# A change to a kernel

A Trainium2 kernel in raw Bass. Each change is traced through the code before it is run; then its result is given, and at the end why.

## The inputs

The reference program's inputs, by name, type and shape:

~~~text
x: float32 [4, 512, 512]
ctx_512: float32 [4, 512, 128]
L0_xattn_W0: float32 [8, 128, 64]
L0_xattn_a_self0: float32 [8, 64]
L0_xattn_a_neigh0: float32 [8, 64]
L0_xattn_b0: float32 [8, 64]
L0_xattn_W1: float32 [8, 512, 64]
L0_xattn_a_self1: float32 [8, 64]
L0_xattn_a_neigh1: float32 [8, 64]
L0_xattn_b1: float32 [8, 64]
L0_ffn_gate_w: float32 [8, 512]
L0_ffn_gate_proj: float32 [8, 352, 512]
L0_ffn_up_proj: float32 [8, 352, 512]
L0_ffn_down_proj: float32 [8, 512, 352]
L1_xattn_W_k: float32 [128, 128]
L1_xattn_b_k: float32 [128]
L1_xattn_ln_gamma: float32 [512]
L1_xattn_ln_beta: float32 [512]
L1_ffn_w_gate: float32 [512, 2048]
L1_ffn_w_up: float32 [512, 2048]
L1_ffn_w_down: float32 [2048, 512]
~~~

## The kernel

This version passes the check below. Parts that the changes do not touch are left out, as marked.

~~~python
from contextlib import ExitStack
import concourse.bass as bass
from concourse import mybir
F32 = mybir.dt.float32
F32R = mybir.dt.float32r
BF16 = mybir.dt.bfloat16
I32 = mybir.dt.int32
ALU = mybir.AluOpType
ACT = mybir.ActivationFunctionType
AX = mybir.AxisListType
P = 128
B, N, D = 4, 512, 512
T = B * N // P
TB = N // P
DC = D // P
CTX = 128
H, FO = 8, 64
E, FE = 8, 352
RE = -(-FE // P)
I = 2048
Q, RQ = I // (4 * P), 4
UNITS = Q * B
ORDER = [(b, (q - b) % Q) for b in range(B) for q in range(Q)]
# ... lines 24 to 30 stand in the diff
SLOPE = 0.2
MASK = 1e10
GAP_MIN = 65536.0
# ... lines 34 to 40 left out
def load_expert(sp, rt, dram, e, gate_up=True, down=True):
    at = slice(e, e + 1) if isinstance(e, int) else bass.ds(e, 1)
    for d in range(DC if gate_up else 0):
# ... lines 44 to 50 left out
        self.eng, self.sem, self.n = eng, sem, 0
# ... lines 52 to 59 left out
class Norm:
    def __init__(self, tag, sb, sem, X, ident, negh, banks, buffers=2, order=None, xn=None):
        self.order = order or [t % len(banks) for t in range(T)]
# ... lines 63 to 113 left out
    def dve_norm(self, eng, t):
# ... lines 115 to 118 left out
        eng.tensor_scalar(self.xn[:, t % self.nb, :], self.X[:, t, :], self.mv[:, t, 0:1], self.rstd[:, t:t + 1],
                          ALU.subtract, ALU.mult).then_inc(self.xn_ready, 1)
# ... lines 121 to 123 left out
        before = [n for n in range(t) if self.order[n] == self.order[t]]
# ... lines 125 to 129 left out
    def act_hi(self, eng, t, hi):
        eng.wait_ge(self.turned, t + 1)
        eng.copy(hi, self.bank(t).rearrange("p (d n) -> p d n", d=DC)).then_inc(self.hi_done, 1)
    def dve_lo(self, eng, t, hi, lo):
        eng.wait_ge(self.hi_done, t + 1)
        eng.tensor_tensor(lo, self.bank(t).rearrange("p (d n) -> p d n", d=DC), hi.bitcast(F32),
                          ALU.subtract).then_inc(self.lo_done, 1)
class Logits:
    XN, BANKS = 8, 3
    def __init__(self, sb, sem, outer, dram, x_t, turn_banks, GS, LT):
        self.dram, self.rt, self.X, self.ident, self.negh = dram, outer["route"], outer["X"], outer["ident"], outer["negh"]
# ... lines 141 to 209 left out
    def act_copy(self, act, t):
        out, bank = self.turned_tile(act, t)
        act.copy(out, bank).then_inc(self.x_copied[t // TB], 1)
# ... lines 213 to 231 left out
class Rank:
# ... lines 233 to 310 left out
    def dve_choose(self, chain, c):
# ... lines 312 to 321 left out
        dve.tensor_tensor(lg[:, s, :], lg[:, s, :], self.lmax[:, s].unsqueeze(2).broadcast_to([P, TB, E]),
                          ALU.subtract).then_inc(self.shifted, 1)
# ... lines 324 to 366 left out
        for k, at in ((0, self.low), (1, self.high)):
# ... lines 368 to 371 left out
        for at in (self.low, self.high):
            ins = dve.tensor_tensor(at[:, :, :], at[:, :, :], self.tw[:, :, :], ALU.mult)
        link(ins)
        for k, at in ((0, self.low), (1, self.high)):
# ... lines 376 to 395 left out
        link(dve.tensor_scalar(self.rt["slot"][:, :], self.pos2[:, :, :].rearrange("p t k -> p (t k)"), -1.0, None,
                               ALU.add))
        dve.tensor_scalar(self.at2[:, 0, :], self.rt["slot"][:, :], 7, None, ALU.arith_shift_right)
        link(dve.tensor_scalar(self.at2[:, 1, :], self.rt["slot"][:, :], P - 1, None, ALU.bitwise_and))
# ... lines 400 to 446 left out
def gather_rows(pool, rt, ident, g, b, got, index_ready):
    at = slice(g, g + 1) if isinstance(g, int) else bass.ds(g, 1)
    pool.tensor_copy(rt["index"][b][:, :], rt["token"][:, at]).then_inc(index_ready, 1)
# ... lines 450 to 453 left out
def route_again(nc, outer, dram):
    with ExitStack() as ctx:
        sems = []
        def sb(name, shape, dt=F32):
            return ctx.enter_context(nc.sbuf_tensor("rl_" + name, shape, dt))
        def sem(name):
            sems.append(nc.alloc_semaphore(name="rl_" + name))
            return sems[-1]
# ... lines 462 to 516 left out
def gat_rows(nc, outer, dram):
    X, ident, negh, flag = outer["X"], outer["ident"], outer["negh"], outer["flag"]
    with ExitStack() as ctx:
        def sb(name, shape, dt=F32):
            return ctx.enter_context(nc.sbuf_tensor("g_" + name, shape, dt))
        sems = []
        def sem(name):
            sems.append(nc.alloc_semaphore(name="ga_" + name))
            return sems[-1]
# ... lines 526 to 531 left out
        w_hi = sb("w_hi", [P, 1 + DC, D], F32R)
        w_lo = sb("w_lo", [P, 1 + DC, D], F32R)
# ... lines 534 to 539 left out
        first = sb("first", [P, P], F32R)
# ... lines 541 to 543 left out
        place = sb("place", [P, T], I32)
# ... lines 545 to 592 left out
        with nc.Block() as block:
# ... lines 594 to 742 left out
            def _(act):
                def ctx_hi(b):
                    act.wait_ge(ld_c[b], 16)
                    act.copy(c_hi[:, b, :], c_raw[:, b, :]).then_inc(c_hi_done, 1)
# ... lines 747 to 753 left out
                def hidden_hi(j):
# ... lines 755 to 758 left out
                    act.copy(h_hi[:, b % 2, fc, :], hbuf[:, j % 3, :]).then_inc(h_hi_done, 1)
# ... lines 760 to 777 left out
                def w1_hi(d):
                    act.copy(w_hi[:, 1 + d, :], w_raw[:, 1 + d, :]).then_inc(w_hi_done, 1)
                act.wait_ge(ld_w0, 16)
                act.copy(w_hi[:, 0, :], w_raw[:, 0, :]).then_inc(w_hi_done, 1)
                ctx_hi(0)
                act.wait_ge(first_made, 2)
                act.copy(first[:, :], first_raw[:, :]).then_inc(first_ready, 1)
# ... lines 785 to 796 left out
                act.copy(b1_hi[:, :], b1_row[:, :]).then_inc(b1_hi_done, 1)
# ... lines 798 to 829 left out
            def _(dve):
# ... lines 831 to 839 left out
                def args_of(b):
# ... lines 841 to 847 left out
                    dve.tensor_tensor(place[:, s], place[:, s], place_tile[:, s], ALU.add).then_inc(place_made, 1)
                def ctx_lo(b):
                    dve.wait_ge(c_hi_done, b + 1)
                    dve.tensor_tensor(c_lo[:, b, :], c_raw[:, b, :], c_hi[:, b, :].bitcast(F32),
                                      ALU.subtract).then_inc(c_lo_done, 1)
# ... lines 853 to 864 left out
                def hidden_lo(j):
                    b, fc = divmod(j, DC)
                    dve.wait_ge(h_hi_done, j + 1)
                    dve.tensor_tensor(h_lo[:, b % 2, fc, :], hbuf[:, j % 3, :], h_hi[:, b % 2, fc, :].bitcast(F32),
                                      ALU.subtract).then_inc(h_lo_done, 1)
# ... lines 870 to 893 left out
                def w1_lo(d):
                    dve.wait_ge(w_hi_done, d + 2)
                    dve.tensor_tensor(w_lo[:, 1 + d, :], w_raw[:, 1 + d, :], w_hi[:, 1 + d, :].bitcast(F32),
                                      ALU.subtract).then_inc(w1_lo_done, 1)
                rank.dve_const(chain)
                dve.wait_ge(w_hi_done, 1)
                dve.tensor_tensor(w_lo[:, 0, :], w_raw[:, 0, :], w_hi[:, 0, :].bitcast(F32),
                                  ALU.subtract).then_inc(w0_lo_done, 1)
# ... lines 902 to 917 left out
                dve.tensor_tensor(b1_lo[:, :], b1_row[:, :], b1_hi[:, :].bitcast(F32),
                                  ALU.subtract).then_inc(b1_lo_done, 1)
# ... lines 920 to 990 left out
        self.eng, self.sem, self.per, self.turn, self.n = eng, sem, per, turn, 0
# ... lines 992 to 997 left out
def gat_general(nc, outer, dram):
    X, ident, negh, ps = (outer[k] for k in ("X", "ident", "negh", "ps"))
    with ExitStack() as ctx:
        def sb(name, shape, dt=F32):
            return ctx.enter_context(nc.sbuf_tensor("gg_" + name, shape, dt))
        sems = []
        def sem(name):
            sems.append(nc.alloc_semaphore(name="gg_" + name))
            return sems[-1]
# ... lines 1007 to 1037 left out
        with nc.Block() as block:
# ... lines 1039 to 1060 left out
            def _(pe):
                pe.wait_ge(ld, 16 * 8)
                pe.wait_ge(head_const, 2)
                for layer in range(2):
                    q = L[layer]
                    first, chunks = (0, 1) if layer == 0 else (1, DC)
# ... lines 1067 to 1109 left out
            def _(dve):
# ... lines 1111 to 1118 left out
                for layer in range(2):
                    q = L[layer]
                    src, chunks = (cT, 1) if layer == 0 else (hT, DC)
                    with dve.Fori(0, T) as t:
# ... lines 1123 to 1132 left out
                        dve.sem_inc(q["neigh_ready"], 1)
# ... lines 1134 to 1189 left out
class Units:
    def __init__(self, tag, outer, w, x_hi, x_lo):
        ps = outer["ps"]
        self.w, self.w_hi, self.w_lo, self.x_hi, self.x_lo = [], [], [], x_hi, x_lo
# ... lines 1194 to 1197 left out
        sem = outer["sem"]
        self.store = outer["w_store"].rearrange("t p s (k n) -> t p s k n", k=3)
        self.got_gu, self.got_dn, self.got_last = (
            [sem(f"{tag}{name}{r}") for r in range(RQ)] for name in ("got_gu", "got_dn", "got_last"))
        self.gates, self.products = sem(tag + "gates"), sem(tag + "products")
# ... lines 1203 to 1208 stand in the diff
        return self.GU[(2 * (RQ * n + r) + 1) % 3]
    @staticmethod
    def down_at(n):
        return 0 if n == UNITS - 1 and FIRST[SPLIT[n]] == n else 2
    def acc(self, n, i):
        return self.ACC[(TB * n + i) % 3]
    def add_weights(self, t):
        self.w.append(t)
        self.w_hi.append(t[:, 0])
        self.w_lo.append(t[:, 1])
# ... lines 1219 to 1237 stand in the diff
                pe.wait_ge((self.silu, self.hid_made)[m % 2], m // 2 + 1)
            for d in range(DC):
                w = slice(P * d, P * d + P)
                ins = product3(pe, bank, self.w_hi[r][:, j, w], self.w_lo[r][:, j, w], x_hi[:, d, :], x_lo[:, d, :],
                               d == 0, d == DC - 1)
            ins.then_inc((self.gates, self.products)[j], 1)
# ... lines 1244 to 1253 stand in the diff
            at = slice(P * i, P * i + P)
            for r in range(RQ):
                ins = product3(pe, self.acc(n, i), self.hid_hi[:, r, at], self.hid_lo[:, r, at], self.w_hi[r][:, k, :],
                               self.w_lo[r][:, k, :], r == 0, r == RQ - 1)
            ins.then_inc(self.acc_done, 1)
# ... lines 1259 to 1264 left out
    def dve_hid(self, dve, n, r, sg, out):
        k = RQ * n + r
        dve.wait_ge(self.silu, k + 1)
        dve.wait_ge(self.products, k + 1)
        dve.tensor_tensor(out, sg[:, k % 2, :], self.up_bank(n, r), ALU.mult).then_inc(self.hid_made, 1)
def moe(nc, outer, dram):
    X, ident, ps, sem, rt = (outer[k] for k in ("X", "ident", "ps", "sem", "route"))
    FP = RE * P
    kd = outer["kv"]
    with ExitStack() as ctx:
        def sb(name, shape, dt=F32):
            return ctx.enter_context(nc.sbuf_tensor("m_" + name, shape, dt))
# ... lines 1277 to 1298 left out
        pre, pre_raw = outer["pre"], outer["pre_raw"]
# ... lines 1300 to 1302 left out
        gamma_ld, key_sum, centred, key_scaled = (sem("kv_" + n) for n in ("gamma_ld", "sum", "centred", "scaled"))
        mean = sb("kv_mean", [P, 2])
        pre_ld, pre_kept = ([sem(f"m_pre_{name}{k}") for k in range(n)] for name, n in (("ld", 4), ("kept", 2)))
        pre_hi, pre_lo = sem("m_pre_hi"), sem("m_pre_lo")
        gu_hi, dn_hi, ld_gu, ld_dn = rt["gu_hi"], rt["dn_hi"], rt["ld_gu"], rt["ld_dn"]
        def table(eng, g):
            at = slice(g, g + 1) if isinstance(g, int) else bass.ds(g, 1)
            return eng.value_load(rt["table"][0:1, at], min_val=0, max_val=2 * MORE - 1)
        def number(entry):
            return (entry & (NEXT - 1)).with_bounds(min_val=1, max_val=E)
        def other(entry):
            return bass.ds(entry & 1, 1)
# ... lines 1315 to 1324 stand in the diff
            return first_key[:, part, :] if b == 0 else keys[("hi", "lo")[part]][:, b - 1, :]
        CUT, MAKE, TURN = {29: 0, 30: 1, 31: 2, 32: 3}, {30: 0, 34: 1, 36: 2, 38: 3}, {31: 0, 35: 1, 37: 2}
        def at_key(g, table):
# ... lines 1328 to 1332 left out
        def moe_sync(sp):
            def reload(e1):
                sp.wait_ge(gu_lo, e1 + 1)
                load_expert(sp, rt, dram, e1 + 1, down=False)
                sp.wait_ge(dn_lo, e1 + 1)
                load_expert(sp, rt, dram, e1 + 1, gate_up=False)
            def body(g, j, i):
                k = j % 2
                sp.wait_ge(y_done, g + 2)
                sp.dma_start(rt["y_dram"][(g - 1) * P:g * P, :], y[:, k, :]).then_inc(stored[k], 16)
# ... lines 1343 to 1368 stand in the diff
            sp.dma_start(rt["y_dram"][(REAL - 1) * P:REAL * P, :], y[:, 0, :]).then_inc(stored[0], 16)
        def moe_gpsimd(pool):
            def split_down(e1, at):
# ... lines 1372 to 1384 stand in the diff
                    gather_rows(pool, rt, ident, g + 3, j % 4, got[j % 4], rt["index_ready"])
# ... lines 1386 to 1397 stand in the diff
            last = pool.value_load(rt["last_block"][0:1, 0:1], min_val=FILLED - 1, max_val=REAL - 1)
            for k, count in ((0, 16 * (last >> 1) + 32), (1, 16 * ((last + 1) >> 1) + 16)):
                pool.wait_ge(stored[k], count)
                pool.tensor_tensor(rt["hold"][:, k:k + 1], ident[:, 0:1], ident[:, 0:1], ALU.mult)
            for k in range(2):
                for t in range(TB):
                    j = 2 * t + k
                    pool.indirect_dma_start(out=early["pair"][j], out_offset=None, in_=rt["y_dram"],
                                            in_offset=bass.IndirectOffsetOnAxis(ap=rt["slot"][:, j:j + 1], axis=0)
                                            ).then_inc(early["fetched"][j], 16)
            for n, (t, k) in enumerate(((0, 0), (1, 0), (0, 1), (1, 1), (2, 0), (3, 0))):
# ... lines 1409 to 1416 left out
        def moe_tensor(pe):
            def turn_rows(b, loads):
                pe.wait_ge(got[b], 16 * loads)
# ... lines 1420 to 1446 left out
            def down(g, k, entry):
# ... lines 1448 to 1490 left out
        def moe_scalar(act):
# ... lines 1492 to 1494 left out
            def hidden_hi(g, k):
                act.wait_ge(h_turned, g + 1)
                act.copy(hT_hi[:, k, :, :], HB.rearrange("p (r n) -> p r n", r=RE)).then_inc(h_hi_done, 1)
            def rows_hi(g, k):
                act.wait_ge(x_turned, g + 1)
                act.copy(xT_hi[:, k, :, :], XB.rearrange("p (d n) -> p d n", d=DC)).then_inc(x_hi_done, 1)
            def result(g, k, stores):
                act.wait_ge(down_done, g + 1)
                act.wait_ge(stored[k], 16 * stores)
                act.copy(y[:, k, :], ACC[k]).then_inc(y_done, 1)
            def split(e1, at, ds):
                act.wait_ge(ld_gu, 16 * DC * e1 + 16 * DC)
                for d in ds:
                    act.copy(rt["gu_w_hi"][:, at, d], rt["raw_gu"][:, d].unsqueeze(1)).then_inc(gu_hi, 1)
            def body(g, j, i):
# ... lines 1510 to 1522 left out
                if not is_last(g):
                    rows_hi(g + 1, 1 - k)
# ... lines 1525 to 1536 stand in the diff
                if b >= 1:
                    for k in range(2):
                        act.wait_ge(pre_kept[k], 16 * (CHUNKS // 2))
                    act.wait_ge(kvT_made, b + 1)
                else:
                    act.wait_ge(key_scaled, 1)
                act.copy(key(b, 0)[:, 0:N], kvT(b)).then_inc(kvT_hi_done, 1)
# ... lines 1544 to 1554 stand in the diff
            act.wait_ge(ld_dn, 16 * RE)
            act.copy(rt["dn_w_hi"][:, 0], rt["raw_dn"]).then_inc(dn_hi, 1)
            act_silu(0, 0)
# ... lines 1558 to 1563 left out
        def moe_vector(dve):
            def rows_lo(g, k):
                dve.wait_ge(x_hi_done, g + 1)
                dve.tensor_tensor(xT_lo[:, k, :, :], XB.rearrange("p (d n) -> p d n", d=DC),
                                  xT_hi[:, k, :, :].bitcast(F32), ALU.subtract).then_inc(x_lo_done, 1)
# ... lines 1569 to 1572 left out
            def hidden_lo(g, k):
                dve.wait_ge(h_hi_done, g + 1)
                dve.tensor_tensor(hT_lo[:, k, :, :], HB.rearrange("p (r n) -> p r n", r=RE),
                                  hT_hi[:, k, :, :].bitcast(F32), ALU.subtract).then_inc(h_lo_done, 1)
# ... lines 1577 to 1582 left out
            def make_kvT(b):
                dve.wait_ge(kvT_done, b + 1)
                dve.tensor_scalar(kvT(b), XB, kd["bk"][:, 0:1], None, ALU.add).then_inc(kvT_made, 1)
            def centre_key():
# ... lines 1587 to 1591 left out
                dve.tensor_scalar(kvT(0), kvT(0), mean[:, 1:2], None, ALU.subtract).then_inc(centred, 1)
# ... lines 1593 to 1596 left out
            def kvT_lo(b):
                dve.wait_ge(kvT_hi_done, KEY_ORDER[b])
                dve.tensor_tensor(key(b, 1)[:, 0:N], kvT(b), key(b, 0)[:, 0:N].bitcast(F32), ALU.subtract
                                  ).then_inc(kvT_lo_done, 1)
            def kv_lo(b):
                dve.wait_ge(kv_hi_done, b + 1)
                dve.tensor_tensor(key(b, 1)[:, N:2 * N], XB, key(b, 0)[:, N:2 * N].bitcast(F32), ALU.subtract
                                  ).then_inc(kv_lo_done, 1)
# ... lines 1605 to 1611 stand in the diff
                dve.tensor_tensor(kd["c_lo"][:, s], kd["c_raw"][:, s], kd["c_hi"][:, s].bitcast(F32), ALU.subtract
                                  ).then_inc(kd_lo, 1)
            def split_down(e1, at):
                dve.wait_ge(ld_dn, 16 * RE * e1 + 16 * RE)
                dve.tensor_copy(rt["dn_w_hi"][:, at], rt["raw_dn"].unsqueeze(1)).then_inc(dn_hi, 1)
# ... lines 1617 to 1647 left out
            dve.tensor_tensor(rt["dn_w_lo"][:, 0], rt["raw_dn"], rt["dn_w_hi"][:, 0].bitcast(F32),
                              ALU.subtract).then_inc(dn_lo, 1)
# ... lines 1650 to 1657 left out
class Later:
    HALVES, HN = 6, N // 2
    def __init__(self, sb, outer):
        self.X, self.ident, self.negh, self.rt = (outer[k] for k in ("X", "ident", "negh", "route"))
        self.keys, self.u, sem = outer["keys"], outer["units"], outer["sem"]
# ... lines 1663 to 1676 left out
        self.var_ready, self.rstd_ready, self.xn_ready, self.turned, self.hi_done, self.lo_done = (
            [sem(f"l_{n}{k}") for k in range(2)] for n in ("var", "rstd", "xn", "turned", "hi", "lo"))
        self.o_done, self.o_hi_done, self.o_lo_done = sem("l_o_done"), sem("l_o_hi_done"), sem("l_o_lo_done")
        self.sim_done, self.sim_free, self.svar_ready, self.rs_ready = (
            sem("l_" + n) for n in ("sim_done", "sim_free", "svar_ready", "rs_ready"))
# ... lines 1682 to 1738 left out
    def pe_similar(self, pe, h):
        pe.wait_ge(self.o_lo_done, h + 1)
        for i in range(2):
            s = slice(P * i, P * i + P)
            product3(pe, self.AT[i], self.o_hi[:, s], self.o_lo[:, s], self.keys["hi"][:, h // 2, 0:N],
                     self.keys["lo"][:, h // 2, 0:N], True, True).then_inc(self.sim_done, 1)
# ... lines 1745 to 1750 left out
    def act_hi(self, act, k, h):
        hi = self.halves(h)[k][0]
        for i in range(2):
            act.wait_ge(self.turned[k], 2 * h + i + 1)
            act.copy(hi[:, :, P * i:P * i + P], self.four(self.AT[i])).then_inc(self.hi_done[k], 1)
    def act_o_hi(self, act, h):
        act.wait_ge(self.o_done, h + 1)
        act.copy(self.o_hi[:, :], self.AT[0][:, 0:self.HN]).then_inc(self.o_hi_done, 1)
# ... lines 1759 to 1786 left out
    def dve_lo(self, dve, k, h):
        hi, lo = self.halves(h)[k]
# ... lines 1789 to 1797 left out
    def dve_centre(self, dve, h):
        for i in range(2):
            m = 2 * h + i
            dve.wait_ge(self.sim_done, m + 1)
# ... lines 1802 to 1825 left out
class First:
    HN = N // 2
    def __init__(self, sb, outer, hid, o_parts):
        self.X, self.ident, self.negh, self.rt = (outer[k] for k in ("X", "ident", "negh", "route"))
        self.keys, self.u, self.later, self.early, sem, ps = (outer["keys"], outer["units"], outer["later"],
                                                              outer["early"], outer["sem"], outer["ps"])
# ... lines 1832 to 1834 left out
        self.first = [outer["first_key"][:, part, :] for part in range(2)]
# ... lines 1836 to 1845 left out
        self.var_ready, self.rstd_ready, self.xn_ready, self.turned, self.hi_done, self.lo_done = (
            [sem(f"a_{n}{k}") for k in range(2)] for n in ("var", "rstd", "xn", "turned", "hi", "lo"))
        self.xn_dve, self.tile_added = sem("a_xn_dve"), sem("a_tile_added")
        self.gram_done, self.gram_hi_done, self.gram_lo_done = (sem("a_gram_" + n) for n in ("done", "hi", "lo"))
# ... lines 1850 to 1852 left out
        self.sim_done, self.sim_free, self.svar_ready, self.rs_ready, self.y_ready, self.prob_ready, self.x_added = (
            sem("a_" + n) for n in ("sim_done", "sim_free", "svar", "rs", "y_ready", "prob_ready", "x_added"))
# ... lines 1855 to 1888 left out
    def pe(self, pe):
# ... lines 1890 to 1901 left out
        def context(p):
            hi, lo = self.first
# ... lines 1904 to 1910 left out
        def gram():
            hi, lo = self.first
# ... lines 1913 to 1922 left out
        def similar(t):
            hi, lo = self.first
# ... lines 1925 to 1927 left out
            product3(pe, self.SIM[t % 3], self.o_hi[:, s], self.o_lo[:, s], hi[:, 0:N], lo[:, 0:N], True, True
                     ).then_inc(self.sim_done, 1)
# ... lines 1930 to 1962 left out
        pe.wait_ge(u.got_gu[0], 16)
# ... lines 1964 to 1967 left out
        pe.wait_ge(u.got_gu[1], 16)
# ... lines 1969 to 1971 left out
        gate_up_half(0, 1, 1).then_inc(u.products, 1)
        gate_up_half(1, 0, 1).then_inc(u.gates, 1)
    def act(self, act):
# ... lines 1975 to 1979 left out
        def hi(k, t):
            to = (self.x_hi, u.x_hi[0])[k]
            act.wait_ge(self.turned[k], t + 1)
            act.copy(to[:, :, P * t:P * t + P], self.four(self.TURN[k][t])).then_inc(self.hi_done[k], 1)
        def o_hi(p):
            cols = slice(self.HN * p, self.HN * p + self.HN)
            act.wait_ge(self.o_done, p + 1)
            act.copy(self.o_hi[:, cols], self.OB[p]).then_inc(self.o_hi_done, 1)
            act.wait_ge(self.o_lo_done, p + 1)
            act.copy(self.o[:, cols], self.OB[p]).then_inc(self.o_copied, 1)
# ... lines 1990 to 1994 left out
        act.copy(self.gram[0][:, :], self.GRAM).then_inc(self.gram_hi_done, 1)
# ... lines 1996 to 2005 left out
    def dve(self, dve, chain):
# ... lines 2007 to 2055 left out
        def scores(t):
            dve.wait_ge(self.rs_ready, t // 2 + 1)
            dve.wait_ge(self.sim_done, t + 1)
# ... lines 2059 to 2067 left out
        def norm(k, t):
            out, done = ((self.xn, self.xn_dve), (self.fxn, self.xn_ready[1]))[k]
            dve.wait_ge(self.rstd_ready[k], (3, t // 2 + 1)[k])
            dve.tensor_scalar(out[:, t, :], self.X[:, t, :], self.mv[:, k, t, 0:1], self.rstd[:, k, t:t + 1],
                              ALU.subtract, ALU.mult).then_inc(done, 1)
# ... lines 2073 to 2116 left out
        for name, slot in steps.items():
            plan.setdefault((name, slot), []).append(h)
    return plan
def ffn(nc, outer, dram, out):
    X, ps, sem, rt = (outer[k] for k in ("X", "ps", "sem", "route"))
    HN = N // 2
    with ExitStack() as ctx:
        def sb(name, shape, dt=F32):
            return ctx.enter_context(nc.sbuf_tensor("f_" + name, shape, dt))
# ... lines 2126 to 2135 left out
        first = First(sb, outer, hid, o_parts)
        mag = outer["kv"]["c_raw"][:, 0:2 * N].rearrange("p (r n) -> p r n", r=RQ)
        spare = outer["raw"][:, 6 * D:6 * D + 5 * HN].bitcast(BF16).rearrange("p (k n) -> p k n", k=10)
# ... lines 2139 to 2141 left out
        LAST = UNITS - 1
        plan = later_plan()
        def due(name, slot):
            return plan.get((name, slot), ())
        def starts(n):
            return n < UNITS and FIRST[SPLIT[n]] == n
        def new(n):
            return (SPLIT[n],) if starts(n) else ()
# ... lines 2150 to 2155 stand in the diff
                    sp.wait_ge(u.acc_free, TB * Q * (c + 1))
                    sp.dma_start(out[c], X[:, TB * c:TB * c + TB, :]).then_inc(stored, 16)
            for i in range(TB):
# ... lines 2159 to 2162 left out
        def ffn_gpsimd(pool):
            def slot_work(slot):
                for h in due("centre", slot):
                    later.pool_rs(pool, h)
                for h in due("add1", slot):
                    later.pool_rstd(pool, 0, h)
                for h in due("prob", slot):
                    later.pool_rstd(pool, 1, h)
                for h in due("fetch0", slot):
                    later.fetch(pool, h, 0)
                for h in due("add0", slot):
                    later.fetch(pool, h, 1)
            first.pool(pool)
            for r in range(1, RQ):
                u.fetch_gate_up(pool, 1, r - 1)
                slot_work(r)
# ... lines 2179 to 2191 stand in the diff
                for r in range(RQ):
                    u.fetch_down(pool, s, r)
        def ffn_tensor(pe):
            def slot_work(slot):
                for h in due("turn0", slot):
                    later.pe_turn(pe, 0, h)
                for h in due("context", slot):
                    later.pe_context(pe, h)
                for h in due("similar", slot):
                    later.pe_similar(pe, h)
                for h in due("turn1", slot):
                    later.pe_turn(pe, 1, h)
            first.pe(pe)
# ... lines 2205 to 2207 left out
            for n in range(1, UNITS):
                for r in range(RQ):
                    slot_work(6 * n + r)
                    if r == 0 and n % Q == 0:
                        pe.wait_ge(later.lo_done[1], TB * (n // Q))
# ... lines 2213 to 2221 left out
        def ffn_scalar(act):
# ... lines 2223 to 2229 left out
            def late(slot):
                for h in due("norm0", slot):
                    later.act_norm(act, 0, h)
                for h in due("exp", slot):
                    later.act_exp(act, h)
                for h in due("norm1", slot):
# ... lines 2236 to 2241 left out
            def round_hid(n):
                act.wait_ge(masked, 2 * n + 2)
                if n >= 1:
# ... lines 2245 to 2250 stand in the diff
                u.act_silu(act, 0, r - 1, sg)
                late(r)
            u.act_silu(act, 0, RQ - 1, sg)
# ... lines 2254 to 2256 left out
            for n in range(1, UNITS):
                for r in range(RQ):
                    if 6 * n + r != 6:
                        early(6 * n + r)
                    u.act_silu(act, n, r, sg)
# ... lines 2262 to 2270 stand in the diff
                act.wait_ge(masked, 2 * LAST + k + 1)
                act.wait_ge(u.acc_done, TB * (LAST - 1) + 2 * k + 2)
                act.copy(hid_hi[:, :, half], hid[:, :, half]).then_inc(u.hid_hi_done, 1)
        def ffn_vector(dve):
# ... lines 2275 to 2277 left out
            def pre(slot):
                for h in due("turn0", slot):
                    later.dve_lo(dve, 0, h)
                for h in due("context", slot):
                    later.dve_o_lo(dve, h)
                for h in due("turn1", slot):
# ... lines 2284 to 2324 left out
            def split(n, r):
                dve.wait_ge(u.hid_hi_done, RQ * n + r + 1)
                dve.tensor_tensor(hid_lo[:, r, :], hid[:, r, :], hid_hi[:, r, :].bitcast(F32),
                                  ALU.subtract).then_inc(u.hid_lo_done, 1)
            def split_half(n, k):
                half = slice(HN * k, HN * k + HN)
                dve.wait_ge(u.hid_hi_done, RQ * n + k + 1)
                dve.tensor_tensor(hid_lo[:, :, half], hid[:, :, half], hid_hi[:, :, half].bitcast(F32),
                                  ALU.subtract).then_inc(u.hid_lo_done, 1)
            def evac(n, *tiles):
                for i in tiles:
# ... lines 2336 to 2341 stand in the diff
                pre(r)
                hidden(0, r)
                post(r)
            pre(6)
            keep_two(0, 0)
            keep_two(0, 1)
            for n in range(1, UNITS):
                if n >= 2:
                    pre(6 * n)
# ... lines 2351 to 2353 left out
                    split(n - 1, r)
                post(6 * n)
                for r in range(1, RQ):
# ... lines 2357 to 2362 stand in the diff
                pre(6 * n + 5)
                evac(n - 1, 1, 2)
                if n == LAST:
                    split_half(n, 0)
                keep_two(n, 1)
# ... lines 2368 to 2373 stand in the diff
    with ExitStack() as ctx:
        def sem(name):
            return ctx.enter_context(nc.semaphore(name))
        def sb(name, shape, dt=F32):
            return ctx.enter_context(nc.sbuf_tensor(name, shape, dt))
# ... lines 2379 to 2384 stand in the diff
            "flag": sb("flag", [1, 1], I32),
            "ps": ctx.enter_context(nc.psum_tensor("ps", [P, 8, 512], F32)),
# ... lines 2387 to 2389 left out
        raw = sb("raw", [P, (2 * DC * FE) + RE * D])
        gu, dn = 2 * DC * FE, RE * D
        outer["raw"] = raw
        outer["w_store"] = nc.dram_tensor("w_scratch", (Q * RQ, P, 2, 3 * D), F32, kind="Internal").ap()
        route_ = outer["route"] = {
            "raw_gu": raw[:, 0:gu].rearrange("p (d k f) -> p d k f", d=DC, k=2),
            "raw_dn": raw[:, gu:gu + dn].rearrange("p (r n) -> p r n", r=RE),
            "slot": sb("slot", [P, 2 * T], I32),
# ... lines 2398 to 2408 left out
            "xn_dram": nc.dram_tensor("xn_scratch", (B * N, D), F32, kind="Internal").ap(),
            "y_dram": nc.dram_tensor("y_scratch", (REAL * P, D), F32, kind="Internal").ap(),
# ... lines 2411 to 2413 left out
        outer["gat_arg"] = [nc.dram_tensor(f"gat_arg{b}", (N, 1), I32, kind="Internal").ap() for b in range(B)]
# ... lines 2415 to 2419 left out
        with ExitStack() as kv_inputs, ExitStack() as experts:
            kv = outer["kv"] = {"loaded": sem("kv_loaded"), "hi": sem("kv_hi")}
            for name, shape, dt in (("c_raw", [P, B * N], F32), ("c_hi", [P, B * N], F32R), ("c_lo", [P, B * N], F32R),
                                    ("wk_hi", [P, CTX], F32R), ("wk_lo", [P, CTX], F32R),
                                    ("bk", [P, 1], F32)):
                kv[name] = kv_inputs.enter_context(nc.sbuf_tensor("kv_" + name, shape, dt))
            with ExitStack() as split_only:
# ... lines 2427 to 2433 stand in the diff
            }
            outer["first_key"] = kv_inputs.enter_context(nc.sbuf_tensor("k_first", [P, 2, 2 * N], F32R))
# ... lines 2436 to 2438 left out
            for i, name in enumerate(("nmean", "ve", "rstd")):
                early[name] = small[:, (16 + 2 * i) * TB:(18 + 2 * i) * TB].rearrange("p (k t) -> p k t", k=2)
            early["pair"] = [raw[:, N * j:N * j + N] for j in range(2 * TB)]
            early["fetched"] = [sem(f"a_fetched{j}") for j in range(2 * TB)]
            early["scaled"], early["added"], early["kv_lo_done"] = sem("a_scaled"), sem("a_added"), sem("kv_lo_done")
            for name, shape in (("gu_w", [P, 2, DC, 2, FE]), ("dn_w", [P, 2, RE, D])):
                for part in ("_hi", "_lo"):
                    route_[name + part] = experts.enter_context(nc.sbuf_tensor(name + part, shape, F32R))
# ... lines 2447 to 2470 left out
def kernel(x, ctx_512, L0_xattn_W0, L0_xattn_a_self0, L0_xattn_a_neigh0, L0_xattn_b0, L0_xattn_W1,
# ... lines 2472 to 2506 left out
    in_map, dram = {}, {}
    for name, v in arrays.items():
        in_map["in_" + name] = np.ascontiguousarray(v)
        dram[name] = nc.dram_tensor("in_" + name, v.shape, mybir.dt.from_np(v.dtype), kind="ExternalInput").ap()
# ... lines 2511 to 2514 left out
~~~

## The check

Each version is built for the chip and then run in the instruction-level simulator with its race detector on. The run must end, and the outputs must be finite and agree with the reference within bounds. A version can fail by a data race, a semaphore race, a deadlock, NaN or inf, wrong values, a read of memory that it has not written, or a refusal by the build. The simulator fills memory that was never written with NaN and refuses most reads of bytes that still belong to an earlier tile.

## Change 1, to the kernel above

~~~diff
--- before.py
+++ after.py
@@ -24,7 +24,8 @@
 SPLIT = [sum(ORDER[k][1] != ORDER[k - 1][1] for k in range(1, n + 1)) for n in range(UNITS)]
 FIRST = [SPLIT.index(s) for s in range(SPLIT[-1] + 1)]
 QUARTER = [ORDER[n][1] for n in FIRST]
-CHUNKS, CW = 2 * Q * RQ, 3 * D // 2
+CHUNKS, CW = 2 * RQ * (Q - 1), 3 * D // 2
+FRESH = (Q - 1,)
 EPS = 1e-5
 EPS_ATT = 1e-6
 SCALE = float(D) ** -0.5
@@ -1203,6 +1204,86 @@
         self.silu, self.hid_made = sem(tag + "silu"), sem(tag + "hid_made")
         self.hid_hi_done, self.hid_lo_done = sem(tag + "hid_hi_done"), sem(tag + "hid_lo_done")
         self.acc_done, self.acc_free = sem(tag + "acc_done"), sem(tag + "acc_free")
+        self.raw = outer["dram"]["ffn"]
+        self.stage = [outer["raw"][:, 4 * D:6 * D]] + [outer["fresh_raw"][:, k, :] for k in range(2)]
+        self.raw_got = [sem(f"{tag}raw_got{k}") for k in range(3)]
+        self.raw_hi, self.raw_lo = sem(tag + "raw_hi"), sem(tag + "raw_lo")
+        self.kept_gu, self.kept_dn = ([sem(f"{tag}kept_{name}{r}") for r in range(RQ)] for name in ("gu", "dn"))
+        self.place = {}
+        for n in range(UNITS):
+            for slot in range(1, RQ + 1):
+                for piece in self.pieces(n, slot):
+                    self.place[piece] = len(self.place)
+    @staticmethod
+    def pieces(n, slot):
+        down = (("down", n - 1, slot - 1),) if n - 1 in FRESH and slot <= RQ // 2 else ()
+        gate_up = (("gate_up", n + 1, slot - 1),) if n + 1 in FRESH else ()
+        return down + gate_up
+    def piece_stage(self, piece):
+        return self.stage[self.place[piece] % 3].rearrange("p (k n) -> p k n", k=2)
+    def piece_tiles(self, piece):
+        kind, s, i = piece
+        return ((i, 0), (i, 1)) if kind == "gate_up" else ((2 * i, 2), (2 * i + 1, 2))
+    def load_piece(self, sp, piece):
+        kind, s, i = piece
+        at, t = self.place[piece], RQ * QUARTER[s]
+        if at >= 3:
+            sp.wait_ge(self.raw_lo, at - 2)
+        if kind == "gate_up":
+            sp.dma_start(self.stage[at % 3], self.raw[t + i][:, 0:2 * D]).then_inc(self.raw_got[at % 3], 16)
+        else:
+            sp.dma_start(self.piece_stage(piece), self.raw[t + 2 * i:t + 2 * i + 2, :, 2 * D:3 * D].rearrange("r p n -> p r n")
+                         ).then_inc(self.raw_got[at % 3], 16)
+    def keep_piece(self, sp, piece):
+        kind, s, i = piece
+        t = RQ * QUARTER[s]
+        sp.wait_ge(self.raw_lo, self.place[piece] + 1)
+        if kind == "gate_up":
+            sp.dma_start(self.store[t + i, :, :, 0:2, :], self.w[i][:, :, 0:2, :].bitcast(F32)).then_inc(self.kept_gu[i], 16)
+        else:
+            for r in (2 * i, 2 * i + 1):
+                sp.dma_start(self.store[t + r, :, :, 2, :], self.w[r][:, :, 2, :].bitcast(F32)).then_inc(self.kept_dn[r], 16)
+    def act_piece(self, act, piece):
+        kind, s, i = piece
+        at, stage = self.place[piece], self.piece_stage(piece)
+        act.wait_ge(self.raw_got[at % 3], 16 * (at // 3) + 16)
+        if kind == "gate_up":
+            act.wait_ge(self.products, RQ * (FIRST[s] - 1) + i + 1)
+            act.copy(self.w_hi[i][:, 0:2, :], stage).then_inc(self.raw_hi, 1)
+        else:
+            act.wait_ge(self.acc_done, TB * FIRST[s])
+            for k, r in enumerate((2 * i, 2 * i + 1)):
+                ins = act.copy(self.w_hi[r][:, 2, :], stage[:, k, :])
+            ins.then_inc(self.raw_hi, 1)
+    def dve_piece(self, dve, piece):
+        kind, s, i = piece
+        stage = self.piece_stage(piece)
+        dve.wait_ge(self.raw_hi, self.place[piece] + 1)
+        if kind == "gate_up":
+            dve.tensor_tensor(self.w_lo[i][:, 0:2, :], stage, self.w_hi[i][:, 0:2, :].bitcast(F32), ALU.subtract
+                               ).then_inc(self.raw_lo, 1)
+        else:
+            for k, r in enumerate((2 * i, 2 * i + 1)):
+                ins = dve.tensor_tensor(self.w_lo[r][:, 2, :], stage[:, k, :], self.w_hi[r][:, 2, :].bitcast(F32),
+                                         ALU.subtract)
+            ins.then_inc(self.raw_lo, 1)
+    @staticmethod
+    def loads(s):
+        return s + 1 - sum(f <= s for f in FRESH)
+    def wait_gate_up(self, pe, n, r):
+        s = SPLIT[n]
+        if s in FRESH:
+            pe.wait_ge(self.raw_lo, self.place["gate_up", s, r] + 1)
+        else:
+            pe.wait_ge(self.got_gu[r], 16 * self.loads(s))
+    def wait_down(self, pe, n, r):
+        s = SPLIT[n]
+        if s in FRESH:
+            pe.wait_ge(self.raw_lo, self.place["down", s, r // 2] + 1)
+        elif self.down_at(n) == 2:
+            pe.wait_ge(self.got_dn[r], 16 * self.loads(s))
+        else:
+            pe.wait_ge(self.got_last[r], 16)
     def gate_bank(self, n, r):
         return self.GU[2 * (RQ * n + r) % 3]
     def up_bank(self, n, r):
@@ -1219,19 +1300,23 @@
     def fetch_gate_up(self, pool, s, r):
         if s >= 1:
             pool.wait_ge(self.products, RQ * (FIRST[s] - 1) + r + 1)
+            if s > FRESH[0]:
+                pool.wait_ge(self.kept_gu[r], 16)
         pool.dma_start(self.w[r][:, :, 0:2, :], self.store[RQ * QUARTER[s] + r, :, :, 0:2, :]).then_inc(self.got_gu[r], 16)
     def fetch_down(self, pool, s, r):
         k = self.down_at(FIRST[s])
         got = self.got_dn if k == 2 else self.got_last
         if k == 2 and s >= 1:
             pool.wait_ge(self.acc_done, TB * FIRST[s])
+            if s > FRESH[0]:
+                pool.wait_ge(self.kept_dn[r], 16)
         elif k == 0:
             pool.wait_ge(self.products, RQ * FIRST[s] + r + 1)
         pool.dma_start(self.w[r][:, :, k, :], self.store[RQ * QUARTER[s] + r, :, :, 2, :]).then_inc(got[r], 16)
     def pe_gate_up(self, pe, n, r, up_only=False):
         c = ORDER[n][0] % 2
         x_hi, x_lo = self.x_hi[c], self.x_lo[c]
-        pe.wait_ge(self.got_gu[r], 16 * (SPLIT[n] + 1))
+        self.wait_gate_up(pe, n, r)
         for j, bank in ((0, self.gate_bank(n, r)), (1, self.up_bank(n, r)))[1 if up_only else 0:]:
             m = 2 * (RQ * n + r) + j - 3
             if m >= 0:
@@ -1244,10 +1329,7 @@
     def pe_down(self, pe, n, tiles):
         k = self.down_at(n)
         for r in range(RQ):
-            if k == 2:
-                pe.wait_ge(self.got_dn[r], 16 * (SPLIT[n] + 1))
-            else:
-                pe.wait_ge(self.got_last[r], 16)
+            self.wait_down(pe, n, r)
         for i in tiles:
             if TB * n + i >= 3:
                 pe.wait_ge(self.acc_free, TB * n + i - 2)
@@ -1315,10 +1397,12 @@
         def pipeline(eng, body):
             for g in range(1, REAL):
                 body(g, (g - 1) % 4, (g - 1) // 4)
-        def chunk(store, i, j):
-            return store[2 * i + j // 2][:, CW * (j % 2):CW * (j % 2) + CW]
-        def chunk_pair(store, i, j):
-            return store[2 * i + j // 2][:, :, CW * (j % 2):CW * (j % 2) + CW]
+        def chunk(m):
+            return dram["ffn"][m // 2][:, CW * (m % 2):CW * (m % 2) + CW]
+        def chunk_pair(m):
+            return outer["w_store"][m // 2][:, :, CW * (m % 2):CW * (m % 2) + CW]
+        SPLITS = {1 + 4 * m // 3: m for m in range(CHUNKS)}
+        LOADS = {g - 3: m for g, m in SPLITS.items() if g > 3}
         def kvT(b):
             return kd["c_raw"][:, N * b:N * b + N]
         def key(b, part):
@@ -1343,26 +1427,26 @@
                 entry = table(sp, g)
                 with sp.If((entry & MORE) != 0):
                     reload((entry & (NEXT - 1)).with_bounds(min_val=1, max_val=E - 2))
-                if g + 2 < CHUNKS:
-                    load_chunk(g, j, i)
+                if g in LOADS:
+                    load_chunk(LOADS[g])
                 if g == GAMMA:
-                    sp.wait_ge(pre_lo, CHUNKS + 1)
+                    sp.wait_ge(pre_lo, CHUNKS)
                     sp.dma_start(outer["gamma_early"], dram["gamma"].broadcast_to([P, N])).then_inc(gamma_ld, 16)
-            def load_chunk(g, j, i):
-                c = (j + 3) % 4
-                sp.wait_ge(pre_lo, g)
-                sp.dma_start(pre_raw[:, c, :], chunk(dram["ffn"], i + (j + 3) // 4, c)).then_inc(pre_ld[c], 16)
+            def load_chunk(m):
+                if m >= 4:
+                    sp.wait_ge(pre_lo, m - 3)
+                sp.dma_start(pre_raw[:, m % 4, :], chunk(m)).then_inc(pre_ld[m % 4], 16)
             sp.wait_ge(gu_lo, 1)
             load_expert(sp, rt, dram, 1, down=False)
             sp.wait_ge(dn_lo, 1)
             load_expert(sp, rt, dram, 1, gate_up=False)
-            sp.dma_start(kd["wk_raw"][:, :], dram["wkT"]).then_inc(kd["loaded"], 16)
+            sp.dma_start(kd["wk_raw"], dram["wkT"]).then_inc(kd["loaded"], 16)
             sp.dma_start(kd["bk"][:, :], dram["bk"]).then_inc(kd["loaded"], 16)
             sp.dma_start(kd["c_raw"][:, :], dram["ctxT"]).then_inc(kd["loaded"], 16)
             for k in range(2):
                 sp.sem_inc(stored[k], 16)
-            for c in range(3):
-                sp.dma_start(pre_raw[:, c, :], chunk(dram["ffn"], 0, c)).then_inc(pre_ld[c], 16)
+            for m in range(2):
+                load_chunk(m)
             reload(1)
             pipeline(sp, body)
             sp.wait_ge(y_done, REAL + 2)
@@ -1372,13 +1456,13 @@
                 pool.wait_ge(dn_hi, e1 + 1)
                 pool.tensor_tensor(rt["dn_w_lo"][:, at], rt["raw_dn"], rt["dn_w_hi"][:, at].bitcast(F32),
                                    ALU.subtract).then_inc(dn_lo, 1)
-            def split_chunk(g, j, i):
-                k = j % 2
-                pool.wait_ge(pre_hi, g)
-                pool.tensor_tensor(pre[:, k, 1, :], pre_raw[:, j, :], pre[:, k, 0, :].bitcast(F32), ALU.subtract
+            def split_chunk(m):
+                k = m % 2
+                pool.wait_ge(pre_hi, m + 1)
+                pool.tensor_tensor(pre[:, k, 1, :], pre_raw[:, m % 4, :], pre[:, k, 0, :].bitcast(F32), ALU.subtract
                                    ).then_inc(pre_lo, 1)
-                pool.wait_ge(pre_lo, g + 1)
-                pool.dma_start(chunk_pair(outer["w_store"], i, j), pre[:, k, :, :].bitcast(F32)).then_inc(pre_kept[k], 16)
+                pool.wait_ge(pre_lo, m + 1)
+                pool.dma_start(chunk_pair(m), pre[:, k, :, :].bitcast(F32)).then_inc(pre_kept[k], 16)
             def body(g, j, i):
                 if g + 3 < REAL:
                     pool.wait_ge(x_turned, g)
@@ -1386,12 +1470,11 @@
                 entry = table(pool, g)
                 with pool.If((entry & NEXT) != 0):
                     split_down(number(entry), other(entry))
-                if g <= CHUNKS:
-                    split_chunk(g, j, i)
+                if g in SPLITS:
+                    split_chunk(SPLITS[g])
             for g in range(1, 4):
                 gather_rows(pool, rt, ident, g, g, got[g], rt["index_ready"])
             split_down(1, slice(1, 2))
-            pool.sem_inc(pre_lo, 1)
             pipeline(pool, body)
             pool.wait_ge(gu_lo, E)
             pool.wait_ge(dn_lo, E)
@@ -1525,12 +1608,12 @@
                 with act.If((entry & NEXT) != 0):
                     split(number(entry), other(entry), (2, 3))
                 result(g - 1, 1 - k, 2 * i + j // 2 + 1)
-                if g <= CHUNKS:
-                    chunk_hi(j, i)
+                if g in SPLITS:
+                    chunk_hi(SPLITS[g])
                 for b in at_key(g, CUT):
                     if b == 0:
                         act.wait_ge(kd["loaded"], 48)
-                        act.copy(kd["wk_hi"][:, :], kd["wk_raw"][:, :]).then_inc(kd["hi"], 1)
+                        act.copy(kd["wk_hi"][:, :], kd["wk_raw"]).then_inc(kd["hi"], 1)
                     s = slice(N * b, N * b + N)
                     act.copy(kd["c_hi"][:, s], kd["c_raw"][:, s]).then_inc(kd["hi"], 1)
             def kvT_hi(b):
@@ -1544,11 +1627,11 @@
             def kv_hi(b):
                 act.wait_ge(kv_turned, b + 1)
                 act.copy(key(b, 0)[:, N:2 * N], XB).then_inc(kv_hi_done, 1)
-            def chunk_hi(j, i):
-                act.wait_ge(pre_ld[j], 16 * i + 16)
-                if 4 * i + j >= 2:
-                    act.wait_ge(pre_kept[j % 2], 32 * i + 16 * (j // 2))
-                act.copy(pre[:, j % 2, 0, :], pre_raw[:, j, :]).then_inc(pre_hi, 1)
+            def chunk_hi(m):
+                act.wait_ge(pre_ld[m % 4], 16 * (m // 4) + 16)
+                if m >= 2:
+                    act.wait_ge(pre_kept[m % 2], 16 * (m // 2))
+                act.copy(pre[:, m % 2, 0, :], pre_raw[:, m % 4, :]).then_inc(pre_hi, 1)
             act.sem_inc(y_done, 2)
             split(0, slice(0, 1), range(DC))
             rows_hi(0, 0)
@@ -1605,7 +1688,7 @@
             def cut(b):
                 if b == 0:
                     dve.wait_ge(kd["hi"], 1)
-                    dve.tensor_tensor(kd["wk_lo"][:, :], kd["wk_raw"][:, :], kd["wk_hi"][:, :].bitcast(F32), ALU.subtract
+                    dve.tensor_tensor(kd["wk_lo"][:, :], kd["wk_raw"], kd["wk_hi"][:, :].bitcast(F32), ALU.subtract
                                       ).then_inc(kd_lo, 1)
                 s = slice(N * b, N * b + N)
                 dve.wait_ge(kd["hi"], b + 2)
@@ -2150,6 +2233,14 @@
         def ffn_sync(sp):
             for name in ("gamma", "beta"):
                 sp.dma_start(outer["keys"][name][:, :], dram[name].broadcast_to([P, N])).then_inc(first.ld_row, 16)
+            order = list(u.place)
+            sp.wait_ge(first.sim_done, TB)
+            for piece in order[:2]:
+                u.load_piece(sp, piece)
+            for k, piece in enumerate(order):
+                if k + 2 < len(order):
+                    u.load_piece(sp, order[k + 2])
+                u.keep_piece(sp, piece)
             for n in range(UNITS):
                 if n % Q == 1 and n > Q:
                     c = n // Q - 1
@@ -2179,13 +2270,14 @@
             u.fetch_gate_up(pool, 1, RQ - 1)
             for n in range(1, UNITS):
                 for s in new(n - 1):
-                    if s >= 1:
+                    if s >= 1 and s not in FRESH:
                         for r in range(RQ):
                             u.fetch_down(pool, s, r)
                 slot_work(6 * n)
                 for r in range(RQ):
                     for s in new(n + 1):
-                        u.fetch_gate_up(pool, s, r)
+                        if s not in FRESH:
+                            u.fetch_gate_up(pool, s, r)
                     if r < RQ - 1:
                         slot_work(6 * n + r + 1)
             for s in new(LAST):
@@ -2245,6 +2337,9 @@
                     act.wait_ge(u.acc_done, TB * n)
                 for r in range(RQ):
                     act.copy(hid_hi[:, r, :], hid[:, r, :]).then_inc(u.hid_hi_done, 1)
+            def split_pieces(n, slot):
+                for piece in u.pieces(n, slot):
+                    u.act_piece(act, piece)
             first.act(act)
             for r in range(1, RQ):
                 early(r)
@@ -2262,9 +2357,12 @@
                     if r == 0:
                         round_hid(n - 1)
                     late(6 * n + r)
+                    if r >= 1:
+                        split_pieces(n, r)
                 early(6 * n + 4)
                 size(n, 0)
                 size(n, 1)
+                split_pieces(n, RQ)
                 early(6 * n + 5)
             for k in range(2):
                 half = slice(HN * k, HN * k + HN)
@@ -2336,6 +2434,9 @@
                     t = TB * ORDER[n][0] + i
                     dve.wait_ge(u.acc_done, TB * n + i + 1)
                     dve.tensor_tensor(X[:, t, :], u.acc(n, i), X[:, t, :], ALU.add).then_inc(u.acc_free, 1)
+            def split_pieces(n, slot):
+                for piece in u.pieces(n, slot):
+                    u.dve_piece(dve, piece)
             first.dve(dve, chain)
             hidden(0, 0)
             for r in range(1, RQ):
@@ -2357,6 +2458,7 @@
                     pre(6 * n + r)
                     hidden(n, r)
                     post(6 * n + r)
+                    split_pieces(n, r)
                 evac(n - 1, 0)
                 pre(6 * n + 4)
                 keep_two(n, 0)
@@ -2368,6 +2470,7 @@
                 if n == LAST:
                     split_half(n, 1)
                 evac(n - 1, 3)
+                split_pieces(n, RQ)
             evac(LAST, 0, 1, 2, 3)
         return ffn_sync, ffn_gpsimd, ffn_tensor, ffn_scalar, ffn_vector
 def build(nc, dram, out):
@@ -2379,6 +2482,7 @@
         outer = {
             "sem": sem,
             "nc": nc,
+            "dram": dram,
             "X": sb("x", [P, T, D]),
             "ident": sb("ident", [P, P]),
             "negh": sb("minus_half", [P, TB]),
@@ -2427,7 +2531,8 @@
                 outer["pre"] = split_only.enter_context(nc.sbuf_tensor("pre", [P, 2, 2, CW], F32R))
                 outer["pre_raw"] = split_only.enter_context(nc.sbuf_tensor("pre_raw", [P, 4, CW], F32))
                 outer["gamma_early"] = outer["pre_raw"][:, 3, 0:N]
-                kv["wk_raw"] = split_only.enter_context(nc.sbuf_tensor("kv_wk_raw", [P, CTX], F32))
+                outer["fresh_raw"] = split_only.enter_context(nc.sbuf_tensor("fresh_raw", [P, 2, 2 * D], F32))
+                kv["wk_raw"] = outer["fresh_raw"][:, 0, 0:CTX]
             outer["keys"] = {
                 **{name: kv_inputs.enter_context(nc.sbuf_tensor("k_" + name, [P, B - 1, 2 * N], F32R))
                    for name in ("hi", "lo")},
~~~

### Trace

1. The diff, in order.
 - Constants: `CHUNKS` becomes `2 * RQ * (Q - 1)`, and `FRESH = (Q - 1,)` is new.
 - `Units`: adds `stage` (raw[:, 4D:6D] and two `fresh_raw` slots), semaphores `raw_got`, `raw_hi`, `raw_lo`, `kept_gu`, `kept_dn`, and the piece methods. `fetch_*`, `pe_gate_up` and `pe_down` get new waits.
 - moe helpers: `chunk(m)`, `chunk_pair(m)`, `SPLITS`, `LOADS`.
 - moe sync: loads by `LOADS`, a preload of `range(2)`, and the `GAMMA` wait lowered to `CHUNKS`.
 - moe gpsimd, scalar: `split_chunk(m)` and `chunk_hi(m)` when `g in SPLITS`; `pool.sem_inc(pre_lo, 1)` removed.
 - moe vector and scalar: `wk_raw` indexed as a view.
 - ffn: sync loads and keeps pieces; gpsimd skips `FRESH`; scalar and vector call `split_pieces`.
 - build: `dram` in `outer`, `fresh_raw` allocated, `wk_raw` a view of it.

2. Constants. I = 2048 gives Q = 4, RQ = 4, UNITS = 16. `ORDER` quarters run 0,1,2,3 | 3,0,1,2 | 2,3,0,1 | 1,2,3,0. Thus `SPLIT` = 0,1,2,3,3,4,5,6,6,7,8,9,9,10,11,12, and `FIRST` = 0,1,2,3,5,6,7,9,10,11,13,14,15. `FRESH` = (3,), `FIRST[3]` = 3, `QUARTER[3]` = 3. `CHUNKS` = 24 covers store rows 0 to 11, quarters 0 to 2; rows 12 to 15 fall to the pieces. The partition of rows is complete.

3. Pieces. `n + 1 in FRESH` holds at n = 2, slots 1 to 4: gate_up 0..3 take places 0..3. `n - 1 in FRESH` holds at n = 4, slots 1 and 2: down 0 and 1 take places 4 and 5. Stage slots are 0,1,2,0,1,2. A load at place 3 waits `raw_lo` >= 1, place 4 waits 2, place 5 waits 3, each the split that frees its slot. `raw_got` targets are 16 for places 0 to 2 and 32 for places 3 to 5. These counts agree.

4. `wait_gate_up` for splits after 3: `loads(s)` = s + 1 - 1, so s = 4 waits for 16 * 4. Fetches for s = 0,1,2,4 number four. `got_dn` counts likewise. `fetch_gate_up` at s > 3 waits `kept_gu[r]` >= 16, which `keep_piece` supplies once per r. For down, piece i raises `kept_dn` for r = 2i and 2i + 1, all four. Closed.

5. `fresh_raw` memory. Do its bytes belong to something else? `split_only` closes before `outer["keys"]`. `pre` is 2*2*768*4 = 12288 bytes, `pre_raw` 12288, `fresh_raw` 8192. Afterwards `keys` hi and lo take 3*1024*4 = 12288 each, and `first_key` takes 8192. If the released bytes are taken again in order, `fresh_raw` lies on `first_key`. `wk_raw` keeps its old start. The piece loads wait `first.sim_done` >= TB, after all four `similar` calls; the Trainium skill on TensorE says matmuls complete in program order, so earlier `gram` and `context` reads would be covered. Their call order is in left-out lines. No fault is shown by the printed ones.

6. moe chunk schedule. `SPLITS = {1 + 4 * m // 3: m ...}` evaluates as 1 + ((4m)//3):
 - m = 0 → g 1; m = 1 → g 2; m = 2 → g 3 (8//3 = 2);
 - m = 3 → g 5; m = 4 → g 6; m = 5 → g 7; m = 6 → g 9;
 - m = 23 → g 31 (92//3 = 30).
 Keys are distinct, so 24 chunks are split.

7. Which instruction loads each chunk? `LOADS = {g - 3: m for g, m in SPLITS.items() if g > 3}`. The filter drops g = 1, 2, 3, that is m = 0, 1, 2. The entries are 2→3, 3→4, 4→5, 6→6, and so on to 28→23. The preload is `for m in range(2): load_chunk(m)`, chunks 0 and 1. Is chunk 2 loaded by either? The removed preload was `for c in range(3)`; the new one stops at 1, and `LOADS` has no value 2. The only other call is `load_chunk(LOADS[g])`. Chunk 2 has no load.

8. What does its consumer do? At g = 3 the scalar engine runs `chunk_hi(2)`: `act.wait_ge(pre_ld[m % 4], 16 * (m // 4) + 16)` is `pre_ld[2]` >= 16. Writers of `pre_ld[2]` are loads with m % 4 = 2: chunks 2, 6, 10, 14, 18, 22. The first that exists is chunk 6, at sync g = 6.

9. Could chunk 6's load satisfy the wait instead, turning this into wrong data? `load_chunk(6)` first runs `sp.wait_ge(pre_lo, m - 3)`, i.e. `pre_lo` >= 3. The starting `pool.sem_inc(pre_lo, 1)` is removed, so `pre_lo` counts finished splits only. The third increment comes from `split_chunk(2)`, which waits `pre_hi` >= 3. The third `pre_hi` comes from `chunk_hi(2)`, the instruction blocked in step 8. Sync can issue loads for m = 3, 4 (`pre_lo` >= 1) and 5 (>= 2), then stalls at 6 at the latest. The cycle is act → `pre_ld[2]` → sync → `pre_lo` → gpsimd → `pre_hi` → act.

10. Does anything break the cycle? `pre_kept` for m = 2 wants `pre_kept[0]` >= 16, supplied by chunk 0, but it comes after the blocked wait. No printed line raises `pre_ld` elsewhere. The semaphores are fresh allocations raised only by DMA completions. The neighbours wait too: act never reaches later `result` calls, so `y_done` stops and sync may stall on `y_done` even before g = 6.

11. Remaining places: the `GAMMA` wait `CHUNKS` matches 24 increments without the seed; `split_chunk` waits m + 1 consistently. The `GAMMA` wait is never reached on the stalled run.

12. Forecast: the ffn additions count correctly, but in moe chunk 2 lies between a preload of two and a `LOADS` filter that removes three. The scalar engine's wait at g = 3 cannot be met on any schedule, before the ffn phase starts. A hang is expected.

Verdict before the run: it deadlocks (chance of passing: 3 in 100).

### Result

The version deadlocked.

~~~text
DeadlockException: Deadlock detected!
simulate(): machine quiescent with 7 timeline(s) still parked — deadlock:
  Core 0: ACT waits for SP, SP waits for ACT.
  The program has branches, so an instruction said to be still to come may never run.
  Core 0: ACT is stuck at I-17236 (EventSemaphore, just before kernel.py:1634): m_pre_ld2 (Sem153) is 0 and must be >= 16. SP I-3874 (DMACopy, kernel.py:1438) would add 16, but comes 70 instructions after I-3698, where SP is stuck; 4 more instructions would add to it.
  Core 0: SP is stuck at I-3698 (DMACopy, kernel.py:1426): m_y_done (Sem135) is 5 and must be >= 6. ACT I-17313 (TensorCopy, kernel.py:1587) would add 1, but comes 28 instructions after I-17236, where ACT is stuck; 35 more instructions would add to it.
  Core 0: DVE is stuck at I-20858 (TensorTensor, kernel.py:1658): m_h_hi_done (Sem132) is 3 and must be >= 4. ACT I-17250 (TensorCopy, kernel.py:1580) would add 1, but comes 6 instructions after I-17236, where ACT is stuck; 35 more instructions would add to it.
  Core 0: PL is stuck at I-5955 (TensorTensor, kernel.py:1462): m_pre_hi (Sem157) is 2 and must be >= 3. ACT I-17237 (TensorCopy, kernel.py:1634) would add 1, but comes 1 instruction after I-17236, where ACT is stuck; 21 more instructions would add to it.
  Core 0: PE is stuck at I-8488 (EventSemaphore, just before kernel.py:58): m_h_lo_done (Sem133) is 3 and must be >= 4. DVE I-20858 (TensorTensor, kernel.py:1658) would add 1, but DVE is stuck at it; 35 more instructions would add to it.
~~~

## Trying a fix

Steps 7 to 9 already found this. ACT stands at `m_pre_ld2`, 0 against 16: chunk 2's missing load. PL's `m_pre_hi`, 2 against 3, follows; SP stops earlier than chunk 6, at `m_y_done` 5 against 6. Preloading three chunks supplies it, because `LOADS` starts at chunk 3.

~~~diff
--- before.py
+++ after.py
@@ -1446,5 +1446,5 @@
             for k in range(2):
                 sp.sem_inc(stored[k], 16)
-            for m in range(2):
+            for m in range(3):
                 load_chunk(m)
             reload(1)
~~~

Chunks 0 to 2 are preloaded and `LOADS` holds 3 to 23, so each of the 24 is loaded once. Slot 2 of `pre_raw` is first used by chunk 2, so its load needs no wait; chunk 6 reuses it after `pre_lo` reaches 3. No space is added. The risk is in what the stall hid: the reuse of `fresh_raw` beside `first_key` and `raw`, and the piece order in ffn, which rest partly on left-out lines. Chance of passing: 83 in 100.

The patched version passed the check.

The pass confirms that the third preload ends the stall and that the ffn additions raise no objection in the simulator; the patched version was not run on a chip. The patch cures the fault and gives up no part of the change. Another place would be `LOADS`: with the filter `g > 2` and the key `max(g - 3, 1)`, SP would load chunk 2 at g = 1, which no run tested.

## Why change 1 failed

The rule that decides the case comes from the code: every consumed chunk needs a load, and the increment that a wait needs must not be queued behind that wait. Before the change, `for c in range(3)` covered the three chunks that the loop did not load. A chip would hang too (not run); the hang-debugging page of the Trainium skill names unsatisfiable semaphore waits as a cause.

The trace in hindsight. Steps 7 and 8 decided it. Step 9 is off in "The cycle is act → `pre_ld[2]` → sync → `pre_lo` → gpsimd → `pre_hi` → act": the reported cycle is ACT and SP through `y_done`, with SP stopped in `body` at g = 4, before any chunk 6 load. Step 10 mentioned that possibility. Step 9's "Sync can issue loads for m = 3, 4 (`pre_lo` >= 1) and 5 (>= 2)" is also wrong about m = 5: that load belongs to g = 4, after the stuck wait, so of these three only m = 3 and 4 were issued. Step 5's ordering of the earlier reads rested on left-out call order and an assumed memory layout; the patched version's pass shows no simulator objection to it and settles nothing about the chip.

To carry over. When a load schedule is split between a preload and a filtered table, list every index and check that each consumed chunk is loaded exactly once, by an instruction not queued behind a wait on its consumer.
